# A change to a kernel

A Trainium2 kernel in raw Bass. Each change is traced through the code before it is run; then its result is given, and at the end why.

## The inputs

From the reference program:

~~~python
kernel_name = 'mk_adaln_d1_jaxref_r8_807a4a'
~~~

The reference program's inputs, by name, type and shape:

~~~text
L0_attn_x: float32 [16, 256, 128]
L0_attn_W_Q: float32 [128, 128]
L0_attn_W_K: float32 [128, 128]
L0_attn_W_V: float32 [128, 128]
L0_attn_W_O: float32 [128, 128]
L0_ffn_ln_w: float32 [128]
L0_ffn_Wg: float32 [128, 8]
L0_ffn_bg: float32 [8]
L0_ffn_W1a: float32 [8, 128, 512]
L0_ffn_b1a: float32 [8, 512]
L0_ffn_W1b: float32 [8, 128, 512]
L0_ffn_b1b: float32 [8, 512]
L0_ffn_W2: float32 [8, 512, 128]
L0_ffn_b2: float32 [8, 128]
L0_c: float32 [16, 128]
L0_wmod: float32 [128, 768]
~~~

## The kernel

This version passes the check below. Parts that the changes do not touch are left out, as marked.

~~~python
from contextlib import ExitStack
import numpy as np
import concourse.bass as bass
from concourse import mybir
F32 = mybir.dt.float32
F16 = mybir.dt.float16
BF16 = mybir.dt.bfloat16
I32 = mybir.dt.int32
U32 = mybir.dt.uint32
ALU = mybir.AluOpType
ACT = mybir.ActivationFunctionType
AX = mybir.AxisListType
P = 128
B, S, D = 16, 256, 128
H, DK = 16, 8
E, K, F = 8, 2, 512
NS = S // P
HG = 4
SLOT = P // HG
FB = F // P
TS = 256
NT = (B * S * K + E * (TS - 1)) // TS
REGION = B * S + TS
ROWS = E * REGION + TS
ROWW = D + 4
W_IDX, W_WGT = D, D + 1
NOUT = B * S * K
CHUNK = F // NS
SM_SCALE = float(1.0 / np.sqrt(np.float32(DK)))
EPS_LN = 1e-5
EPS_RMS = float(np.finfo(np.float32).eps)
MASKED = -1e30
C_COS, C_SIN, C_E, C_BASE, C_TOK, C_POW, C_J = 0, 8, 16, 24, 32, 36, 40
NC32 = C_J + NT + 1
class Steps:
    def __init__(self, sem, names):
        self.sem, self.names = sem, names.split()
    def after(self, n, name):
        return times(n, len(self.names), self.names.index(name) + 1)
def times(n, k, c=0):
    m, r, unroll = n
    return m * (unroll * k) + (r * k + c)
def plus(n, by):
    m, r, unroll = n
    return m + (r + by) // unroll, (r + by) % unroll, unroll
def due(count):
    return not isinstance(count, int) or count > 0
def build(nc, x_in, wq, wk, wv, wo, ln_w, wg, bg, w1a, b1a, w1b, b1b, w2, b2, c_in, wmod, const32,
          const16, constb, dummy_in, out):
    ctx = ExitStack()
    with ctx:
        def sb(name, shape, dt=F32):
            return ctx.enter_context(nc.sbuf_tensor(name, shape, dt))
        def sem(name):
            return ctx.enter_context(nc.semaphore(name))
        def steps(name, names):
            return Steps(sem(name), names)
        mod_rows = nc.dram_tensor("mod_rows", [B, 4 * D], F32).ap()
        rows = nc.dram_tensor("expert_rows", [ROWS, ROWW], F32).ap()
        outs = nc.dram_tensor("expert_outs", [NOUT, D], F32).ap()
# ... lines 61 to 73 left out
        shift_in = sb("shift_in", [P, B])
        w_hi = sb("w_hi", [P, 4, D], F16)
        w_lo = sb("w_lo", [P, 4, D], F16)
        wg_sb = sb("wg_sb", [P, E])
# ... lines 78 to 87 left out
        st0 = sb("st0", [P, NS, 6])
        mv0 = sb("mv0", [P, NS, 2])
        ve0 = sb("ve0", [P, NS])
        rstd0 = sb("rstd0", [P, NS])
        xhat0 = sb("xhat0", [P, NS, D])
        ht32 = sb("ht32", [P, S])
# ... lines 94 to 99 left out
        qk_tok = sb("qk_tok", [P, 2, NS, 2 * H, SLOT], F16)
        qk_t = sb("qk_t", [P, 2, 2 * HG, S], F16)
        k_pad = sb("k_pad", [P, 2, H, S], F16)
        nmax = sb("nmax", [P, H, 3])
        q_max = sb("q_max", [P, 2, HG, S], F16)
        v_aug = sb("v_aug", [P, 2, NS, H, SLOT])
        probs = sb("probs", [P, 4, S + P])
        o_t = sb("o_t", [P, 2, HG, S])
        mod_b = sb("mod_b", [P, 2, 4 * D])
        rsum = sb("rsum", [P, NS, H])
# ... lines 110 to 152 left out
        silu_a = sb("silu_a", [P, FB, TS])
        h32 = sb("h32", [P, FB, TS])
        hh = sb("hh", [P, 2, FB, TS], F16)
        hl = sb("hl", [P, 2, FB, TS], F16)
        yb = sb("yb", [P, 2, NS, D])
        y_sb = sb("y_sb", [P, 4, NS, D])
        gb_sb = k_pad[:, 0].rearrange("p h t -> p (h t)").bitcast(F32).rearrange("p (b d) -> p b d", d=D)
        free = we_lo[:].rearrange("p n f -> p (n f)").bitcast(F32)
        def last(start, blocks):
            return free[:, start * NS * D:(start + blocks) * NS * D]
        y_in = last(0, 8).rearrange("p (r s k d) -> p r s k d", s=NS, k=K, d=D)
        ysum = last(8, 4).rearrange("p (r s d) -> p r s d", s=NS, d=D)
        ygate = last(12, 4).rearrange("p (r s d) -> p r s d", s=NS, d=D)
        res = last(16, 4).rearrange("p (r s d) -> p r s d", s=NS, d=D)
        banks = [ctx.enter_context(nc.psum_tensor(f"bank{i}", [P, 512], F32)) for i in range(8)]
        row_bank, col_bank = banks[0:2], banks[2:4]
        o_bank, chain_a, chain_b, tail_bank = banks[4:8]
        chain_a16, chain_b16 = chain_a[:].bitcast(F16), chain_b[:].bitcast(F16)
        c_in_sem, w_in_sem, wmod_in_sem, consts_in = sem("c_in"), sem("w_in"), sem("wmod_in"), sem("consts_in")
        b1_in_sem, dummy_in_sem = sem("b1_in"), sem("dummy_in")
        x_in0, x_in1 = sem("x_in0"), sem("x_in1")
        moe_consts_in = sem("moe_consts_in")
        dummies_out = sem("dummies_out")
        mod_out, gb_in = sem("mod_out"), sem("gb_in")
        init_vec, init_pool = sem("init_vec"), sem("init_pool")
        setup_pe = steps("setup_pe", "c_t w_t mod_t b1_t")
        setup_act = steps("setup_act", "silu w_hi b1")
        setup_vec = steps("setup_vec", "scale shift copied w_lo abs_a abs_b sign_a sign_b sgn_a sgn_b gate_a gate_b plus1")
        wstage_in = [sem("wstage_in0"), sem("wstage_in1")]
        mod_in = [sem("mod_in0"), sem("mod_in1")]
        pad_in = [[[sem(f"pad_in{h}{p}{g}") for g in range(HG)] for p in range(2)] for h in range(2)]
        pe0 = steps("pe0", "x_t proj0 proj1 t0 t1")
        vecn = steps("vecn", "stats0 stats1 aggr0 aggr1 var xhat0 xhat1")
        pooln = steps("pooln", "rstd")
        vec0 = steps("vec0", "cos0 sin0a sin0b cos1 sin1a sin1b hi0 hi1")
        act0 = steps("act0", "h32 h_hi v0 v1 khi0 khi1 ev0 ev1 w_hi")
        pool0 = steps("pool0", "h_lo zero_m turn0 turn1 qlo0 klo0 qlo1 klo1 w_lo")
        rows_ready, max_ready = sem("rows_ready"), sem("max_ready")
        vec1 = steps("vec1", "m0a m1a m0b m1b")
        pe1 = steps("pe1", "ta tb")
        act1 = steps("act1", "v_aug eva evb")
        cols_ready, probs_ready, probs_used, group_saved = sem("cols_ready"), sem("probs_ready"), sem("probs_used"), sem("group_saved")
        pe3a = steps("pe3a", "o0 o1 on_t wo")
        vec3a = steps("vec3a", "rs0 on0 rs1 on1 on_lo gated")
        act3a = steps("act3a", "on_hi")
        pool3a = steps("pool3a", "resid")
        pe3b = steps("pe3b", "xn_t logits")
        vec3b = steps("vec3b", "stats0 stats1 aggr0 aggr1 var xhat0 xhat1 ms xn0 xn1 logits max0 max1 idx0 idx1 idxf chosen member gap")
        act3b = steps("act3b", "sq0 sq1 xn_t xn_hi egap")
        act_place = steps("act_place", "copy")
        pool3b = steps("pool3b", "rstd scaled shifted rms xn_lo")
        pe_rank = steps("pe_rank", "ranks")
        vec_place = steps("vec_place", "rank filled den w1 at w2 pos_f pos_i tok tok_on")
        sent = [sem("sent0"), sem("sent1")]
        table = sem("table")
        padded = sem("padded")
        g_arrived = [sem(f"g_arrived{r}") for r in range(4)]
        named = steps("named", "number weight")
        pe_x = sem("pe_x")
        act_x = sem("act_x")
        pe_ab, act_silu, vec_h, act_hh, vec_hl = sem("pe_ab"), sem("act_silu"), sem("vec_h"), sem("act_hh"), sem("vec_hl")
        pe_y, vec_y, act_y = sem("pe_y"), sem("vec_y"), sem("act_y")
        y_sent = [sem(f"y_sent{r}") for r in range(4)]
        y_back = [sem(f"y_back{r}") for r in range(4)]
        pool_sum, vec_gate, vec_res = sem("pool_sum"), sem("vec_gate"), sem("vec_res")
        out_done = [sem(f"out_done{r}") for r in range(4)]
        TABLE_STEPS = 18
        N_CONST = 3
        N_MOE_CONST = 4
        def number(n):
            return n // 2, n % 2, 2
        def pipeline(eng, iteration):
            def one(i):
                iteration(number(i), *(0 <= i + n < B for n in (-3, -2, -1, 0, 1, 2, 3)))
            for i in range(-3, 5):
                one(i)
            with eng.Fori(2, (B - 3) // 2) as m:
                iteration((m, 1, 2), *[True] * 7)
                iteration((m + 1, 0, 2), *[True] * 7)
            for i in range(B - 3, B + 3):
                one(i)
        def is_first(i, n):
            return isinstance(i[0], int) and times(i, 1) == n
        def tile_number(n):
            return n // 4, n % 4, 4
        def experts_of(eng):
            regs = [eng.alloc_register(f"expert{r}") for r in range(4)]
            before = [eng.alloc_register(f"expert_before{r}") for r in range(2)]
            def read(j):
                m, r, _ = j
                if r == 0:
                    for n in range(2):
                        eng.reg_mov(before[n], regs[2 + n] if due(times(j, 1)) else 0)
                    eng.load(regs, tile_e[0:1, bass.ds(4 * m, 4)])
                known = before + regs
                return [eng.snap(known[2 + r - n], min_val=0, max_val=E - 1) for n in range(3)]
            return read
        def pad_experts(eng, first):
            ends = [eng.alloc_register(f"end{n}") for n in range(4)]
            eng.load(ends, tab_i[0:1, 0, first:first + 4])
            for end in ends:
                v = eng.snap(end, min_val=0, max_val=ROWS - TS)
                eng.dma_start(rows[bass.ds(v, TS), :].rearrange("(s p) w -> p s w", p=P), dummy_sb[:]).then_inc(padded, 16)
        def in_fours(eng, first, end, body):
            start = max(4, (first + 3) // 4 * 4)
            for n in range(first, start):
                body((n // 4, n % 4, 4))
            eights = (end - start) // 8
            with eng.Fori(0, eights) as q:
                for r in range(8):
                    body((2 * q + (start // 4 + r // 4), r % 4, 4))
            for n in range(start + 8 * eights, end):
                body((n // 4, n % 4, 4))
# ... lines 266 to 271 left out
        def _(sp):
# ... lines 273 to 281 left out
            sp.dma_start(b2_sb[:], b2.unsqueeze(0).broadcast_to([P, E, D])).then_inc(moe_consts_in, 16)
            for n, b1 in enumerate((b1a, b1b)):
                sp.dma_start(b1_rows[:, n, :], b1.rearrange("e (c f) -> (e c) f", f=P)).then_inc(b1_in_sem, 16)
            sp.dma_start(dummy_sb[:], dummy_in.rearrange("(s p) w -> p s w", p=P)).then_inc(dummy_in_sem, 16)
            sp.wait_ge(init_pool, 2)
            def iteration(i, placing, routing, closing, s2, s1, s0, norm):
                if is_first(i, -1):
                    sp.wait_ge(setup_vec.sem, len(setup_vec.names))
                    sp.dma_start(mod_rows, mod_sb[:]).then_inc(mod_out, 16)
                    sp.wait_ge(dummy_in_sem, 16)
                    sp.dma_start(rows[E * REGION:, :].rearrange("(s p) w -> p s w", p=P), dummy_sb[:]).then_inc(dummies_out, 16)
                if is_first(i, 0):
                    sp.wait_ge(mod_out, 16)
                if s0:
                    b = plus(i, 2)
                    m, par, _ = b
                    if due(pool0.after(plus(b, -2), "w_lo")):
                        sp.wait_ge(pool0.sem, pool0.after(plus(b, -2), "w_lo"))
                    sp.dma_start(wstage[:, par, 0, :], w1a_v[m, par]).then_inc(wstage_in[par], 16)
                    sp.dma_start(wstage[:, par, 1, :], w1b_v[m, par]).then_inc(wstage_in[par], 16)
                    sp.dma_start(wstage[:, par, 2, :].rearrange("p (c d) -> p c d", d=D), w2_v[m, par]).then_inc(wstage_in[par], 16)
                if s2:
                    m, par, _ = i
                    if due(pool3b.after(plus(i, -2), "shifted")):
                        sp.wait_ge(pool3b.sem, pool3b.after(plus(i, -2), "shifted"))
                    sp.dma_start(mod_b[:, par, :], mod_rows[bass.ds(times(i, 1), 1), :].broadcast_to([P, 4 * D])).then_inc(mod_in[par], 16)
                if s0:
                    b = plus(i, 2)
                    par = b[1]
                    sp.wait_ge(act0.sem, act0.after(b, "ev1"))
                    for half in range(2):
                        if due(times(plus(b, -2), H, 8 * (half + 1))):
                            sp.wait_ge(cols_ready, times(plus(b, -2), H, 8 * (half + 1)))
                        for g in range(HG):
                            at = slice(SLOT * g, SLOT * g + SLOT)
                            heads = k_pad[at, par, :, :].rearrange("p (j g) t -> p j g t", g=HG)[:, 2 * half:2 * half + 2, g, :]
                            sp.dma_start(heads, qk_t[at, par, HG + 2 * half:HG + 2 * half + 2, :]).then_inc(pad_in[half][par][g], 16)
            pipeline(sp, iteration)
            sp.wait_ge(cols_ready, B * H)
            sp.dma_start(gb_sb, mod_rows[:, 3 * D:].unsqueeze(0).broadcast_to([P, B, D])).then_inc(gb_in, 16)
            sp.wait_ge(table, 1)
            pad_experts(sp, 0)
            sp.wait_ge(padded, 16 * E)
            sp.wait_ge(sent[0], 64 * B // 2)
            sp.wait_ge(sent[1], 64 * B // 2)
            sp.wait_ge(dummies_out, 16)
            sp.wait_ge(table, TABLE_STEPS)
            def load(j):
                r = j[1]
                if due(times(plus(j, -4), 1, 1)):
                    sp.wait_ge(pe_x, times(plus(j, -4), 1, 1))
                    sp.nop(nofuse=True)
                    sp.wait_ge(named.sem, named.after(plus(j, -4), "weight"))
                    sp.nop(nofuse=True)
                v = sp.value_load(tile_row[0:1, bass.ds(times(j, 1), 1)], min_val=0, max_val=ROWS - TS)
                sp.dma_start(g_in[:, r, :, :], rows[bass.ds(v, TS), :].rearrange("(s p) w -> p s w", p=P)).then_inc(g_arrived[r], 16)
            in_fours(sp, 0, NT, load)
            for r in range(4):
                sp.wait_ge(y_sent[r], 32 * ((NT - r + 3) // 4))
            back = outs.rearrange("(b s p k) d -> b p s k d", s=NS, p=P, k=K)
            def finish(n):
                m, r, _ = n
                if due(times(plus(n, -4), 1, 1)):
                    sp.wait_ge(pool_sum, times(plus(n, -4), 1, 1))
                sp.dma_start(y_in[:, r], back[times(n, 1)]).then_inc(y_back[r], 16)
            in_fours(sp, 0, B, finish)
            for r in range(4):
                sp.wait_ge(out_done[r], 16 * (B // 4))
        @block.gpsimd
        def _(pool):
            for par in range(2):
                nc.gpsimd.memset(k_pad[:, par].rearrange("p h t -> p (h t)").bitcast(F32), 0.0).then_inc(init_pool, 1)
            nc.gpsimd.memset(v_aug[:], 0.0).then_inc(init_pool, 1)
            pool.wait_ge(init_pool, 3)
            nc.gpsimd.memset(v_aug[:, :, :, :, DK:DK + 1], 1.0).then_inc(init_pool, 1)
            nc.gpsimd.memset(send[:], 0.0).then_inc(init_pool, 1)
            pool.wait_ge(consts_in, 16 * N_CONST)
            pool.wait_ge(init_vec, 2)
            power = c32[:, C_POW:C_POW + NS]
            def send_rows(b, n):
                s, k = n // K, n % K
                pool.wait_ge(vec_place.sem, vec_place.after(b, "tok"))
                pool.wait_ge(act_place.sem, act_place.after(b, "copy"))
                pool.nop(nofuse=True)
                pool.indirect_dma_start(out=rows, out_offset=bass.IndirectOffsetOnAxis(ap=pos_i[:, b[1], s, k:k + 1], axis=0),
                                        in_=send[:, b[1], k, s, :], in_offset=None).then_inc(sent[b[1]], 16)
            def iteration(i, placing, routing, closing, s2, s1, s0, norm):
                bn, b0, ba, bb, bs = plus(i, 3), plus(i, 2), plus(i, -1), plus(i, -2), plus(i, -3)
                if s0:
                    pool.wait_ge(act0.sem, act0.after(b0, "h_hi"))
                    nc.gpsimd.tensor_tensor(ht_lo[:], ht32[:], ht_hi[:], ALU.subtract).then_inc(pool0.sem, 1)
                    if due(pe1.after(plus(b0, -2), "tb")):
                        pool.wait_ge(pe1.sem, pe1.after(plus(b0, -2), "tb"))
                    pool.nop(nofuse=True)
                    nc.gpsimd.memset(qk_tok[:, b0[1], :, 0:H, 3 * DK:3 * DK + 1], 0.0).then_inc(pool0.sem, 1)
                if routing:
                    par = bb[1]
                    pool.wait_ge(vec3b.sem, vec3b.after(bb, "var"))
                    nc.gpsimd.tensor_tensor(rstd3[:], ve3[:], power, ALU.pow).then_inc(pool3b.sem, 1)
                    pool.wait_ge(vec3b.sem, vec3b.after(bb, "xhat1"))
                    nc.gpsimd.tensor_tensor(h_s[:], xhat3[:], mod_b[:, par, 2 * D:3 * D].unsqueeze(1).broadcast_to([P, NS, D]), ALU.mult).then_inc(pool3b.sem, 1)
                    pool.wait_ge(pool3b.sem, pool3b.after(bb, "scaled"))
                    nc.gpsimd.tensor_tensor(h_m[:], h_s[:], mod_b[:, par, D:2 * D].unsqueeze(1).broadcast_to([P, NS, D]), ALU.add).then_inc(pool3b.sem, 1)
                if s0:
                    add_turned(b0, 0)
                    add_turned(b0, 1)
                if routing:
                    pool.wait_ge(vec3b.sem, vec3b.after(bb, "ms"))
                    nc.gpsimd.tensor_tensor(rms[:], ms[:], power, ALU.pow).then_inc(pool3b.sem, 1)
                if s0:
                    low_parts(b0, 0)
                    low_parts(b0, 1)
                if placing:
                    send_rows(bs, 0)
                if placing:
                    send_rows(bs, 1)
                if norm:
                    pool.wait_ge(vecn.sem, vecn.after(bn, "var"))
                    nc.gpsimd.tensor_tensor(rstd0[:], ve0[:], power, ALU.pow).then_inc(pooln.sem, 1)
                if placing:
                    send_rows(bs, 2)
                if routing:
                    pool.wait_ge(act3b.sem, act3b.after(bb, "xn_hi"))
                    words = send[:, bb[1], 0, :, 0:D].bitcast(F16)
                    nc.gpsimd.tensor_tensor(words[:, :, D:2 * D], xn[:], words[:, :, 0:D], ALU.subtract).then_inc(pool3b.sem, 1)
                if closing:
                    pool.wait_ge(vec3a.sem, vec3a.after(ba, "gated"))
                    xs = x_sb[:, bass.ds(times(ba, NS), NS), :]
                    nc.gpsimd.tensor_tensor(xs, xs, gated[:], ALU.add).then_inc(pool3a.sem, 1)
                if placing:
                    send_rows(bs, 3)
                if s0:
                    at = bass.ds(times(b0, CHUNK), CHUNK)
                    pool.wait_ge(act0.sem, act0.after(b0, "w_hi"))
                    nc.gpsimd.tensor_tensor(we_lo[:, :, at], wstage[:, b0[1]], we_hi[:, :, at], ALU.subtract).then_inc(pool0.sem, 1)
            def add_turned(b, s):
                pool.wait_ge(vec0.sem, vec0.after(b, f"sin{s}b"))
                nc.gpsimd.tensor_tensor(turned[:, s], turn_c[:, s], turn_s[:, s], ALU.add).then_inc(pool0.sem, 1)
            def low_parts(b, s):
                slots = qk_tok[:, b[1], s].rearrange("p h (c w) -> p h c w", w=DK)
                pool.wait_ge(vec0.sem, vec0.after(b, f"hi{s}"))
                nc.gpsimd.tensor_tensor(slots[:, 0:H, 1, :], turned[:, s, 0:H], slots[:, 0:H, 0, :], ALU.subtract).then_inc(pool0.sem, 1)
                pool.wait_ge(act0.sem, act0.after(b, f"khi{s}"))
                nc.gpsimd.tensor_tensor(slots[:, H:, 2, :], turned[:, s, H:], slots[:, H:, 0, :], ALU.subtract).then_inc(pool0.sem, 1)
            pipeline(pool, iteration)
            def name_rows(j):
                m, r, _ = j
                pool.wait_ge(g_arrived[r], times((m, 0, 1), 16, 16))
                if due(times((m, 0, 1), 32)):
                    pool.wait_ge(y_sent[r], times((m, 0, 1), 32))
                pool.nop(nofuse=True)
                nc.gpsimd.tensor_copy(number_of[:, r], g_in[:, r, :, W_IDX].bitcast(I32)).then_inc(named.sem, 1)
                nc.gpsimd.tensor_copy(weight_of[:, r], g_in[:, r, :, W_WGT]).then_inc(named.sem, 1)
            def scatter(j, more=True):
                r = j[1]
                if more:
                    name_rows(plus(j, 2))
                pool.wait_ge(act_y, times(j, NS, NS))
                pool.nop(nofuse=True)
                for s in range(NS):
                    pool.indirect_dma_start(out=outs, out_offset=bass.IndirectOffsetOnAxis(ap=number_of[:, r, s:s + 1], axis=0),
                                            in_=y_sb[:, r, s, :], in_offset=None, bounds_check=NOUT - 1, oob_is_err=False).then_inc(y_sent[r], 16)
# ... lines 444 to 448 left out
            def finish(n):
                m, r, _ = n
                pool.wait_ge(y_back[r], times((m, 0, 1), 16, 16))
                if due(times(plus(n, -4), 1, 1)):
                    pool.wait_ge(vec_gate, times(plus(n, -4), 1, 1))
                nc.gpsimd.tensor_tensor(ysum[:, r], y_in[:, r, :, 0, :], y_in[:, r, :, 1, :], ALU.add).then_inc(pool_sum, 1)
            in_fours(pool, 0, B, finish)
        @block.scalar
        def _(act):
# ... lines 458 to 465 left out
            act.wait_ge(setup_pe.sem, 2)
            nc.scalar.activation(w_hi[:], banks[2][:].rearrange("p (n d) -> p n d", d=D), ACT.Copy).then_inc(setup_act.sem, 1)
            act.wait_ge(setup_vec.sem, 2)
            act.wait_ge(init_pool, 4)
            def iteration(i, placing, routing, closing, s2, s1, s0, norm):
                b0, b1, ba, bb, bs = plus(i, 2), plus(i, 1), plus(i, -1), plus(i, -2), plus(i, -3)
                if is_first(i, -1):
                    act.wait_ge(setup_pe.sem, 4)
                    nc.scalar.activation(b1_sb[:], o_bank[:, 0:2 * E * FB].rearrange("p (n c) -> p n c", n=2), ACT.Copy).then_inc(setup_act.sem, 1)
                for k in range(H):
                    if s2:
# ... lines 477 to 479 left out
                        nc.scalar.activation(probs[:, k % 4], col_bank[k % 2][:, 0:S + P], ACT.Exp, scale=SM_SCALE).then_inc(probs_ready, 1)
                        if k % HG == 1 and k > 1:
                            save_group(i, k // HG - 1)
                    if closing and k == 1:
                        save_group(ba, HG - 1)
                    if s2 and k == 1:
                        save_queries(i, 1)
                    if s1:
                        if k == 2:
                            act.wait_ge(act0.sem, act0.after(b1, "v1"))
                            nc.scalar.activation(v_aug[:, b1[1], :, :, 0:DK], v_sb[:, b1[1]].rearrange("p s (h w) -> p s h w", w=DK), ACT.Copy).then_inc(act1.sem, 1)
                        if k == 9:
                            save_queries(b1, 0)
                    if placing and k == 5:
                        act.wait_ge(pool3b.sem, pool3b.after(bs, "xn_lo"))
                        nc.scalar.activation(send[:, bs[1], 1, :, 0:D].bitcast(F16), send[:, bs[1], 0, :, 0:D].bitcast(F16), ACT.Copy).then_inc(act_place.sem, 1)
                    if closing and k == 10:
                        act.wait_ge(pe3a.sem, pe3a.after(ba, "on_t"))
                        nc.scalar.activation(on_hi[:], tail_bank[:, 0:S], ACT.Copy).then_inc(act3a.sem, 1)
                    if routing:
                        if k == 6:
# ... lines 501 to 503 left out
                        if k == 12:
                            act.wait_ge(pe3b.sem, pe3b.after(bb, "xn_t"))
                            nc.scalar.activation(xn_t[:], chain_a[:, 0:S], ACT.Copy).then_inc(act3b.sem, 1)
                        if k == 13:
                            if due(times((bb[0], 0, 1), 64)):
                                act.wait_ge(sent[bb[1]], times((bb[0], 0, 1), 64))
                            nc.scalar.activation(send[:, bb[1], 0, :, 0:D].bitcast(F16)[:, :, 0:D], xn[:], ACT.Copy).then_inc(act3b.sem, 1)
                        if k == 15:
                            act.wait_ge(vec3b.sem, vec3b.after(bb, "gap"))
                            nc.scalar.activation(egap[:], gap[:], ACT.Exp).then_inc(act3b.sem, 1)
                    if s0:
                        if k == 0:
                            act.wait_ge(pe0.sem, pe0.after(b0, "x_t"))
                            at = bass.ds(times(b0, 1), 1)
                            nc.scalar.activation(ht32[:], chain_a[:, 0:S], ACT.Identity, scale=scale_in[:, at], bias=shift_in[:, at]).then_inc(act0.sem, 1)
                            nc.scalar.activation(ht_hi[:], chain_a[:, 0:S], ACT.Identity, scale=scale_in[:, at], bias=shift_in[:, at]).then_inc(act0.sem, 1)
                        if k in (3, 4):
                            t = k - 3
                            act.wait_ge(pe0.sem, pe0.after(b0, f"proj{t}"))
                            nc.scalar.activation(v_sb[:, b0[1], t, :], (chain_b, chain_a)[t][:, 2 * D:3 * D], ACT.Copy).then_inc(act0.sem, 1)
                        if k in (7, 8):
                            t = k - 7
                            act.wait_ge(pool0.sem, pool0.after(b0, f"turn{t}"))
                            slots = qk_tok[:, b0[1], t].rearrange("p h (c w) -> p h c w", w=DK)
                            nc.scalar.activation(slots[:, H:, 0:2, :], turned[:, t, H:].unsqueeze(2).broadcast_to([P, H, 2, DK]), ACT.Copy).then_inc(act0.sem, 1)
                        if k in (10, 12):
                            t = (k - 10) // 2
                            act.wait_ge(pe0.sem, pe0.after(b0, f"t{t}"))
                            half = (chain_a16, chain_b16)[t]
                            nc.scalar.activation(qk_t[:, b0[1], :, P * t:P * t + P], half.rearrange("p (j t) -> p j t", t=P), ACT.Copy).then_inc(act0.sem, 1)
                        if k == 14:
                            act.wait_ge(wstage_in[b0[1]], times((b0[0], 0, 1), 48, 48))
                            nc.scalar.activation(we_hi[:, :, bass.ds(times(b0, CHUNK), CHUNK)], wstage[:, b0[1]], ACT.Copy).then_inc(act0.sem, 1)
            def save_group(b, j):
                act.wait_ge(probs_used, times(b, H, HG * (j + 1)))
                nc.scalar.activation(o_t[:, b[1], j, :], o_bank[:, 0:S], ACT.Copy).then_inc(group_saved, 1)
            def save_queries(b, half):
                act.wait_ge(pe1.sem, pe1.after(b, "t" + "ab"[half]))
                nc.scalar.activation(q_max[:, b[1], 2 * half:2 * half + 2, :], chain_b16[:, 0:2 * S].rearrange("p (j t) -> p j t", t=S), ACT.Copy).then_inc(act1.sem, 1)
            pipeline(act, iteration)
            nc.scalar.preload_act_table(ACT.Silu)
            act.wait_ge(table, 1)
            pad_experts(act, 4)
            act.wait_ge(table, TABLE_STEPS)
            def save_x(j):
                act.wait_ge(pe_x, times(j, 1, 1))
                if due(times(plus(j, -2), FB, FB)):
                    act.wait_ge(pe_ab, times(plus(j, -2), FB, FB))
                nc.scalar.activation(xt[:, j[1] % 2], (chain_a16, chain_b16)[j[1] % 2][:, 0:2 * TS].rearrange("p (h t) -> p h t", t=TS), ACT.Copy).then_inc(act_x, 1)
            def high(j, f):
                act.wait_ge(vec_h, times(j, FB, f + 1))
                if due(times(plus(j, -2), 1, 1)):
                    act.wait_ge(pe_y, times(plus(j, -2), 1, 1))
                nc.scalar.activation(hh[:, j[1] % 2, f], h32[:, f], ACT.Copy).then_inc(act_hh, 1)
            def weigh(j):
                r = j[1]
                if due(times((j[0], 0, 1), 32)):
                    act.wait_ge(y_sent[r], times((j[0], 0, 1), 32))
                act.wait_ge(vec_y, times(j, 1, 1))
                act.wait_ge(named.sem, named.after(j, "weight"))
                for s in range(NS):
                    nc.scalar.activation(y_sb[:, r, s], yb[:, r % 2, s], ACT.Copy, scale=weight_of[:, r, s:s + 1]).then_inc(act_y, 1)
            experts = experts_of(act)
            def tile(j, more=True, finished=True):
# ... lines 568 to 588 left out
            def store(n):
                m, r, _ = n
                act.wait_ge(vec_res, times(n, 1, 1))
                act.dma_start(out_v[times(n, 1)], res[:, r]).then_inc(out_done[r], 16)
            in_fours(act, 0, B, store)
        @block.vector
        def _(vec):
# ... lines 596 to 600 left out
            def statistics(b, vecs, st):
                for s in range(NS):
                    nc.vector.bn_stats(st[:, s], x_sb[:, bass.ds(times(b, NS, s), 1), :].rearrange("p o d -> p (o d)")).then_inc(vecs.sem, 1)
            def moments(b, vecs, st, mv):
                vec.wait_ge(vecs.sem, vecs.after(b, "stats1"))
                vec.nop(nofuse=True)
                for s in range(NS):
                    nc.vector.bn_aggr(mv[:, s], st[:, s]).then_inc(vecs.sem, 1)
            def variance(b, vecs, mv, ve):
                vec.wait_ge(vecs.sem, vecs.after(b, "aggr1"))
                nc.vector.tensor_scalar(ve[:], mv[:, :, 1], EPS_LN, None, ALU.add).then_inc(vecs.sem, 1)
            def normed(b, vecs, pools, mv, rstd, xhat):
                vec.wait_ge(pools.sem, pools.after(b, "rstd"))
                for s in range(NS):
                    nc.vector.tensor_scalar(xhat[:, s], x_sb[:, bass.ds(times(b, NS, s), 1), :].rearrange("p o d -> p (o d)"),
                                            mv[:, s, 0:1], rstd[:, s:s + 1], ALU.subtract, ALU.mult).then_inc(vecs.sem, 1)
            def turn(b, s):
                qk = (chain_b, chain_a)[s][:, 0:2 * D].rearrange("p (h w) -> p h w", w=DK)
                w = DK // 2
                vec.wait_ge(act0.sem, act0.after(b, f"v{s}"))
                halves = (chain_b, chain_a)[s][:, 0:2 * D].rearrange("p (h w) -> p h w", w=w)
                nc.vector.tensor_tensor(turn_c[:, s].rearrange("p h (u w) -> p (h u) w", w=w), halves,
                                        cos[:, s].unsqueeze(1).broadcast_to([P, 4 * H, w]), ALU.mult).then_inc(vec0.sem, 1)
                sn = sin[:, s].unsqueeze(1).broadcast_to([P, 2 * H, w])
                nc.vector.scalar_tensor_tensor(out=turn_s[:, s, :, 0:w], in0=qk[:, :, w:], scalar=-1.0, in1=sn, op0=ALU.mult, op1=ALU.mult).then_inc(vec0.sem, 1)
                nc.vector.tensor_tensor(turn_s[:, s, :, w:], qk[:, :, 0:w], sn, ALU.mult).then_inc(vec0.sem, 1)
            def high_queries(b, s):
                vec.wait_ge(pool0.sem, pool0.after(b, f"turn{s}"))
                slots = qk_tok[:, b[1], s].rearrange("p h (c w) -> p h c w", w=DK)
                nc.vector.tensor_copy(slots[:, 0:H, 0:3:2, :], turned[:, s, 0:H].unsqueeze(2).broadcast_to([P, H, 2, DK])).then_inc(vec0.sem, 1)
            def max_of(b, k):
                vec.wait_ge(rows_ready, times(b, H, k + 1))
                nc.vector.tensor_reduce(nmax[:, k], row_bank[k % 2][:, 0:3 * P].rearrange("p (c t) -> p c t", t=P), AX.X, ALU.max, negate=True).then_inc(max_ready, 1)
            def place_max(b, half):
                vec.wait_ge(max_ready, times(b, H, 8 * (half + 1)))
                heads = slice(8 * half, 8 * half + 8)
                nc.vector.tensor_copy(qk_tok[:, b[1], 0, heads, 3 * DK], nmax[:, heads, 0]).then_inc(vec1.sem, 1)
                nc.vector.tensor_tensor(qk_tok[:, b[1], 1, heads, 3 * DK], nmax[:, heads, 1], nmax[:, heads, 2], ALU.min).then_inc(vec1.sem, 1)
            def divide(b, s):
                vec.wait_ge(pe3a.sem, pe3a.after(b, f"o{s}"))
                o = tail_bank[:].rearrange("p (h w) -> p h w", w=SLOT)
                nc.vector.reciprocal(rsum[:, s], o[:, :, DK]).then_inc(vec3a.sem, 1)
                vec.wait_ge(vec3a.sem, vec3a.after(b, f"rs{s}"))
                nc.vector.tensor_tensor(o_n[:, s].rearrange("p (h w) -> p h w", w=DK), o[:, :, 0:DK],
                                        rsum[:, s].unsqueeze(2).broadcast_to([P, H, DK]), ALU.mult).then_inc(vec3a.sem, 1)
            def low_out(b):
                vec.wait_ge(act3a.sem, act3a.after(b, "on_hi"))
                nc.vector.tensor_tensor(on_lo[:], tail_bank[:, 0:S], on_hi[:], ALU.subtract).then_inc(vec3a.sem, 1)
            def gate_out(b):
                m, par, _ = b
                vec.wait_ge(pe3a.sem, pe3a.after(b, "wo"))
                vec.wait_ge(mod_in[par], times((m, 0, 1), 16, 16))
                nc.vector.tensor_tensor(gated[:], tail_bank[:, 0:S].rearrange("p (s d) -> p s d", d=D),
                                        mod_b[:, par, 0:D].unsqueeze(1).broadcast_to([P, NS, D]), ALU.mult).then_inc(vec3a.sem, 1)
            def mean_square(b):
                vec.wait_ge(act3b.sem, act3b.after(b, "sq1"))
                nc.vector.tensor_scalar(ms[:], ssum[:], 1.0 / D, EPS_RMS, ALU.mult, ALU.add).then_inc(vec3b.sem, 1)
            def scale_norm(b):
                vec.wait_ge(pool3b.sem, pool3b.after(b, "rms"))
                for s in range(NS):
                    nc.vector.scalar_tensor_tensor(out=xn[:, s], in0=h_m[:, s], scalar=rms[:, s:s + 1], in1=lnw_sb[:], op0=ALU.mult, op1=ALU.mult).then_inc(vec3b.sem, 1)
# ... lines 662 to 709 left out
                if k == 10:
                    vec.wait_ge(vec_place.sem, vec_place.after(b, "tok"))
                    nc.vector.tensor_scalar(tok[:], tok[:], float(S * K), None, ALU.add).then_inc(vec_place.sem, 1)
            def iteration(i, placing, routing, closing, s2, s1, s0, norm):
                bn, b0, b1, ba, bb, bs = plus(i, 3), plus(i, 2), plus(i, 1), plus(i, -1), plus(i, -2), plus(i, -3)
                if is_first(i, -2):
                    set_up()
                if is_first(i, 0):
                    vec.wait_ge(moe_consts_in, 16 * N_MOE_CONST)
                for k in range(H):
                    if s1:
                        max_of(b1, k)
                        if k == 7:
                            place_max(b1, 0)
                    if s0:
                        if k in (5, 6):
                            turn(b0, k - 5)
                        if k in (7, 8):
                            high_queries(b0, k - 7)
                    if closing:
                        if k == 4:
                            divide(ba, 0)
                        if k == 8:
                            divide(ba, 1)
                        if k == 11:
                            low_out(ba)
                        if k == 14:
                            gate_out(ba)
                    if norm:
                        if k == 10:
                            if is_first(bn, 0):
                                vec.wait_ge(x_in0, 16)
                            if is_first(bn, 2):
                                vec.wait_ge(x_in1, 16)
                            statistics(bn, vecn, st0)
                        if k == 11:
                            moments(bn, vecn, st0, mv0)
                        if k == 12:
                            variance(bn, vecn, mv0, ve0)
                        if k == 14:
                            normed(bn, vecn, pooln, mv0, rstd0, xhat0)
                    if routing:
                        if k == 0:
                            vec.wait_ge(pool3a.sem, pool3a.after(bb, "resid"))
                            statistics(bb, vec3b, st3)
                        if k == 1:
                            moments(bb, vec3b, st3, mv3)
                        if k == 3:
                            normed(bb, vec3b, pool3b, mv3, rstd3, xhat3)
                        if k == 7:
                            mean_square(bb)
                        if k == 9:
                            scale_norm(bb)
                        if k >= 13:
                            route(bb, k - 13)
                    if placing:
                        place(bs, k)
                    if routing and k == 1:
                        variance(bb, vec3b, mv3, ve3)
                if s1:
                    place_max(b1, 1)
            def set_up():
                vec.wait_ge(setup_pe.sem, 3)
                nc.vector.tensor_scalar(scale_in[:], banks[1][:, B:2 * B], 1.0, None, ALU.add).then_inc(setup_vec.sem, 1)
                nc.vector.tensor_copy(shift_in[:], banks[1][:, 0:B]).then_inc(setup_vec.sem, 1)
                nc.vector.tensor_copy(mod_sb[:], banks[3][0:B, :]).then_inc(setup_vec.sem, 1)
                vec.wait_ge(setup_act.sem, 2)
                nc.vector.tensor_tensor(w_lo[:], banks[2][:].rearrange("p (n d) -> p n d", d=D), w_hi[:], ALU.subtract).then_inc(setup_vec.sem, 1)
                gate = mod_sb[:].rearrange("p (g d) -> p g d", d=D)
                vec.wait_ge(setup_vec.sem, 4)
# ... lines 780 to 833 left out
            def low(j, f):
                vec.wait_ge(act_hh, times(j, FB, f + 1))
                nc.vector.tensor_tensor(hl[:, j[1] % 2, f], h32[:, f], hh[:, j[1] % 2, f], ALU.subtract).then_inc(vec_hl, 1)
            experts = experts_of(vec)
            def tile(j, finished=True):
# ... lines 839 to 841 left out
                for f in range(FB):
                    vec.wait_ge(act_silu, times(j, FB, f + 1))
                    if due(times(plus(j, -1), FB, f + 1)):
                        vec.wait_ge(vec_hl, times(plus(j, -1), FB, f + 1))
                    nc.vector.scalar_tensor_tensor(out=h32[:, f], in0=banks[f][:, TS:2 * TS], scalar=b1_sb[:, 1, bass.ds(e * FB + f, 1)],
                                                   in1=silu_a[:, f], op0=ALU.add, op1=ALU.mult).then_inc(vec_h, 1)
                    if f >= 2:
# ... lines 849 to 852 left out
            def bias_out(j, e):
                vec.wait_ge(pe_y, times(j, 1, 1))
                if due(times(plus(j, -2), NS, NS)):
                    vec.wait_ge(act_y, times(plus(j, -2), NS, NS))
                y = (o_bank, tail_bank)[j[1] % 2]
                nc.vector.tensor_tensor(yb[:, j[1] % 2], y[:, 0:NS * D].rearrange("p (s d) -> p s d", d=D),
                                        b2_sb[:, bass.ds(e, 1), :].broadcast_to([P, NS, D]), ALU.add).then_inc(vec_y, 1)
# ... lines 860 to 866 left out
            def finish(n):
                m, r, _ = n
                vec.wait_ge(pool_sum, times(n, 1, 1))
                nc.vector.tensor_tensor(ygate[:, r], ysum[:, r], gb_sb[:, bass.ds(times(n, 1), 1), :].broadcast_to([P, NS, D]), ALU.mult).then_inc(vec_gate, 1)
                vec.wait_ge(vec_gate, times(n, 1, 1))
                if due(times((m, 0, 1), 16)):
                    vec.wait_ge(out_done[r], times((m, 0, 1), 16))
                nc.vector.tensor_tensor(res[:, r], ygate[:, r], x_sb[:, bass.ds(times(n, NS), NS), :], ALU.add).then_inc(vec_res, 1)
            in_fours(vec, 0, B, finish)
        @block.tensor
        def _(pe):
            mm = nc.tensor.matmul
            def halves(o, l_hi, l_lo, r_hi, r_lo, start=True, stop=True):
                mm(o, l_hi, r_hi, start=start, stop=False, skip_group_check=True)
                mm(o, l_hi, r_lo, start=False, stop=False, skip_group_check=True)
                return mm(o, l_lo, r_hi, start=False, stop=stop, skip_group_check=True)
# ... lines 883 to 892 left out
            mm(banks[3][0:B, :], silu_c[:], wmod_sb[:, 2 * D:6 * D], start=True, stop=True).then_inc(setup_pe.sem, 1)
            pe.wait_ge(consts_in, 16 * N_CONST)
            pe.wait_ge(init_vec, 2)
            def turn_biases():
                pe.wait_ge(b1_in_sem, 32)
                for n in range(2):
                    t = nc.tensor.transpose(o_bank[:, E * FB * n:E * FB * (n + 1)], b1_rows[:, n, :], ident32[0:E * FB, 0:E * FB])
                t.then_inc(setup_pe.sem, 1)
            def project(b, s):
                at = slice(P * s, P * s + P)
                o = (chain_b, chain_a)[s][:, 0:3 * D]
                halves(o, ht_hi[:, at], ht_lo[:, at], w_hi[:, 0:3, :].rearrange("p n d -> p (n d)"), w_lo[:, 0:3, :].rearrange("p n d -> p (n d)")).then_inc(pe0.sem, 1)
            def turn_tile(b, s):
                o = (chain_a16, chain_b16)[s]
                tok_q = qk_tok[:, b[1], s].rearrange("p (j g) w -> p j (g w)", g=HG)
                for j in range(2 * HG):
                    t = nc.tensor.transpose(o[:, P * j:P * j + P], tok_q[:, j, :], ident16)
                t.then_inc(pe0.sem, 1)
            def turn_max(b, half):
                for j in range(2):
                    for s in range(NS):
                        q = qk_tok[:, b[1], s].rearrange("p (j g) w -> p j (g w)", g=HG)[:, 2 * half + j, :]
                        t = nc.tensor.transpose(chain_b16[:, S * j + P * s:S * j + P * s + P], q, ident16)
                t.then_inc(pe1.sem, 1)
            def masks(o, mask):
                diagonal = o[:, 0:4 * P].rearrange("p (c t) -> p c t", t=2 * P)[:, :, 0:P]
                return mm(diagonal, ident16, mask.unsqueeze(1).broadcast_to([P, 2, P]), start=False, stop=True, skip_group_check=True)
            def scores_by_query(b, k):
                j, par = k // HG, b[1]
                if k % 8 < HG:
                    pe.wait_ge(pad_in[k // 8][par][k % HG], times((b[0], 0, 1), 16, 16))
                if due(times(b, H, k - 1)):
                    pe.wait_ge(max_ready, times(b, H, k - 1))
                o = row_bank[k % 2]
                mm(o[:, 0:P], qk_t[:, par, j, 0:P], k_pad[:, par, k, 0:P], start=True, stop=False, skip_group_check=True)
                mm(o[:, P:3 * P], qk_t[:, par, j, P:], k_pad[:, par, k, :], start=False, stop=False, skip_group_check=True)
                masks(o, mask_q).then_inc(rows_ready, 1)
            def scores_by_key(b, k):
                j, par = k // HG, b[1]
                if k % 8 == 0:
                    pe.wait_ge(act1.sem, act1.after(b, "ev" + "ab"[k // 8]))
                if due(times(b, H, k - 1)):
                    pe.wait_ge(probs_ready, times(b, H, k - 1))
                o = col_bank[k % 2]
                mm(o[:, 0:S], k_pad[:, par, k, 0:P], q_max[:, par, j, :], start=True, stop=False, skip_group_check=True)
                mm(o[:, S:S + P], k_pad[:, par, k, P:], q_max[:, par, j, P:], start=False, stop=False, skip_group_check=True)
                masks(o, mask_k).then_inc(cols_ready, 1)
            def values(b, k):
                g, par = k % HG, b[1]
                if g == 0:
                    if due(times(b, HG, k // HG)):
                        pe.wait_ge(group_saved, times(b, HG, k // HG))
                pe.wait_ge(probs_ready, times(b, H, k + 1))
                at = slice(SLOT * g, SLOT * g + SLOT)
                mm(o_bank[at, 0:S], v_aug[:, par, 0, k, :], probs[:, k % 4, 0:S], start=True, stop=False, skip_group_check=True)
                mm(o_bank[at, P:S], v_aug[:, par, 1, k, :], probs[:, k % 4, S:], start=False, stop=True, skip_group_check=True).then_inc(probs_used, 1)
            def out_rows(b, s):
                if s == 0:
                    pe.wait_ge(group_saved, times(b, HG, HG))
                    if due(vec_place.after(plus(b, -2), "filled")):
                        pe.wait_ge(vec_place.sem, vec_place.after(plus(b, -2), "filled"))
                else:
                    pe.wait_ge(vec3a.sem, vec3a.after(b, "on0"))
                for j in range(HG):
                    t = nc.tensor.transpose(tail_bank[:, P * j:P * j + P], o_t[:, b[1], j, P * s:P * s + P], ident32[:])
                t.then_inc(pe3a.sem, 1)
            def ranks(b):
                pe.wait_ge(vec3b.sem, vec3b.after(b, "member"))
                two = member[:].rearrange("p s e -> p (s e)")
                mm(tail_bank[:, 0:2 * E], before16, two, start=True, stop=False, skip_group_check=True)
                mm(tail_bank[:, E:2 * E], ones16, member[:, 0], start=False, stop=False, skip_group_check=True)
                mm(tail_bank[:, 2 * E:3 * E], ones16, member[:, 0], start=False, stop=False, skip_group_check=True)
                mm(tail_bank[:, 2 * E:3 * E], ones16, member[:, 1], start=False, stop=True, skip_group_check=True).then_inc(pe_rank.sem, 1)
            def iteration(i, placing, routing, closing, s2, s1, s0, norm):
                b0, b1, ba, bb, bs = plus(i, 2), plus(i, 1), plus(i, -1), plus(i, -2), plus(i, -3)
                if is_first(i, -1):
# ... lines 969 to 972 left out
                for k in range(H):
# ... lines 974 to 977 left out
                    if k < 2 and closing:
                        values(ba, H - 2 + k)
                    if k % HG == 3 and s2:
                        values(i, k - 3)
                    if k >= 2 and k % HG != 2 and s2:
                        values(i, k - 2)
                    if k == 0 and placing:
# ... lines 985 to 987 left out
                    if k == 1 and s2:
                        pe.wait_ge(vec1.sem, vec1.after(i, "m1b"))
                        if s1:
                            pe.wait_ge(act0.sem, act0.after(b1, "ev1"))
                        turn_max(i, 1)
                    if k == 9 and s1:
# ... lines 994 to 999 left out
                    if closing:
# ... lines 1001 to 1009 left out
                        if k == 13:
                            pe.wait_ge(vec3a.sem, vec3a.after(ba, "on_lo"))
                            for s in range(NS):
                                at = slice(P * s, P * s + P)
                                t = halves(tail_bank[:, at], on_hi[:, at], on_lo[:, at], w_hi[:, 3], w_lo[:, 3], start=(s == 0))
                            t.then_inc(pe3a.sem, 1)
                    if s0:
                        if k == 0:
                            pe.wait_ge(vecn.sem, vecn.after(b0, "xhat1"))
                            if due(act0.after(plus(b0, -1), "ev0")):
                                pe.wait_ge(act0.sem, act0.after(plus(b0, -1), "ev0"))
                            if placing:
                                pe.wait_ge(vec3b.sem, vec3b.after(bs, "logits"))
# ... lines 1023 to 1025 left out
                        if k == 3:
                            if is_first(i, -2):
                                pe.wait_ge(setup_vec.sem, 4)
                            pe.wait_ge(pool0.sem, pool0.after(b0, "h_lo"))
                            if due(act0.after(plus(b0, -1), "ev1")):
                                pe.wait_ge(act0.sem, act0.after(plus(b0, -1), "ev1"))
                            if s2:
                                pe.wait_ge(act1.sem, act1.after(i, "evb"))
# ... lines 1034 to 1045 left out
                    if routing:
                        if k == 12:
                            pe.wait_ge(act0.sem, act0.after(b0 if s0 else number(B - 1), "ev0"))
                            if due(vec3b.after(plus(bb, -1), "logits")):
                                pe.wait_ge(vec3b.sem, vec3b.after(plus(bb, -1), "logits"))
# ... lines 1051 to 1061 left out
            def turn_rows(j):
                r = j[1]
                pe.wait_ge(g_arrived[r], times((j[0], 0, 1), 16, 16))
                if due(times(plus(j, -2), 1, 1)):
                    pe.wait_ge(act_x, times(plus(j, -2), 1, 1))
                o = (chain_a16, chain_b16)[r % 2]
                for h in range(2):
                    for s in range(NS):
                        words = g_in[:, r, s, 0:D].bitcast(F16)
                        t = nc.tensor.transpose(o[:, TS * h + P * s:TS * h + P * s + P], words[:, D * h:D * h + D], ident16)
                t.then_inc(pe_x, 1)
# ... lines 1073 to 1105 left out
            def tile_and_last(j, more=True):
                e, last = hidden(j, more)
                project_out(plus(j, -1), last)
                return e
# ... lines 1110 to 1130 left out
    after = p[None, :] > p[:, None]
# ... lines 1132 to 1135 left out
_INS = ['L0_attn_x', 'L0_attn_W_Q', 'L0_attn_W_K', 'L0_attn_W_V', 'L0_attn_W_O', 'L0_ffn_ln_w', 'L0_ffn_Wg', 'L0_ffn_bg',
        'L0_ffn_W1a', 'L0_ffn_b1a', 'L0_ffn_W1b', 'L0_ffn_b1b', 'L0_ffn_W2', 'L0_ffn_b2', 'L0_c', 'L0_wmod']
def kernel(**inputs):
# ... lines 1139 to 1147 left out
    for name, a in named:
        arrays[f"in_{name}_dram"] = a
        args.append(nc.dram_tensor(f"in_{name}_dram", a.shape, _mybir.dt.from_np(a.dtype), kind="ExternalInput").ap())
    o = nc.dram_tensor("out_0_dram", (B, S, D), F32, kind="ExternalOutput").ap()
# ... lines 1152 to 1155 left out
~~~

## The check

Each version is built for the chip and then run in the instruction-level simulator with its race detector on. The run must end, and the outputs must be finite and agree with the reference within bounds. A version can fail by a data race, a semaphore race, a deadlock, NaN or inf, wrong values, a read of memory that it has not written, or a refusal by the build. The simulator fills memory that was never written with NaN and refuses most reads of bytes that still belong to an earlier tile.

## Change 1, to the kernel above

~~~diff
--- before.py
+++ after.py
@@ -185,7 +185,7 @@
         vecn = steps("vecn", "stats0 stats1 aggr0 aggr1 var xhat0 xhat1")
         pooln = steps("pooln", "rstd")
         vec0 = steps("vec0", "cos0 sin0a sin0b cos1 sin1a sin1b hi0 hi1")
-        act0 = steps("act0", "h32 h_hi v0 v1 khi0 khi1 ev0 ev1 w_hi")
+        act0 = steps("act0", "h32 h_hi v0 v1 khi0 khi1 ev0 ev1_keys ev1 w_hi")
         pool0 = steps("pool0", "h_lo zero_m turn0 turn1 qlo0 klo0 qlo1 klo1 w_lo")
         rows_ready, max_ready = sem("rows_ready"), sem("max_ready")
         vec1 = steps("vec1", "m0a m1a m0b m1b")
@@ -308,7 +308,7 @@
                 if s0:
                     b = plus(i, 2)
                     par = b[1]
-                    sp.wait_ge(act0.sem, act0.after(b, "ev1"))
+                    sp.wait_ge(act0.sem, act0.after(b, "ev1_keys"))
                     for half in range(2):
                         if due(times(plus(b, -2), H, 8 * (half + 1))):
                             sp.wait_ge(cols_ready, times(plus(b, -2), H, 8 * (half + 1)))
@@ -530,7 +530,12 @@
                             t = (k - 10) // 2
                             act.wait_ge(pe0.sem, pe0.after(b0, f"t{t}"))
                             half = (chain_a16, chain_b16)[t]
-                            nc.scalar.activation(qk_t[:, b0[1], :, P * t:P * t + P], half.rearrange("p (j t) -> p j t", t=P), ACT.Copy).then_inc(act0.sem, 1)
+                            half = half.rearrange("p (j t) -> p j t", t=P)
+                            if t == 0:
+                                nc.scalar.activation(qk_t[:, b0[1], :, 0:P], half, ACT.Copy).then_inc(act0.sem, 1)
+                            else:
+                                nc.scalar.activation(qk_t[:, b0[1], HG:, P:], half[:, HG:], ACT.Copy).then_inc(act0.sem, 1)
+                                nc.scalar.activation(qk_t[:, b0[1], 0:HG, P:], half[:, 0:HG], ACT.Copy).then_inc(act0.sem, 1)
                         if k == 14:
                             act.wait_ge(wstage_in[b0[1]], times((b0[0], 0, 1), 48, 48))
                             nc.scalar.activation(we_hi[:, :, bass.ds(times(b0, CHUNK), CHUNK)], wstage[:, b0[1]], ACT.Copy).then_inc(act0.sem, 1)
@@ -736,17 +741,17 @@
                         if k == 14:
                             gate_out(ba)
                     if norm:
-                        if k == 10:
+                        if k == 7:
                             if is_first(bn, 0):
                                 vec.wait_ge(x_in0, 16)
                             if is_first(bn, 2):
                                 vec.wait_ge(x_in1, 16)
                             statistics(bn, vecn, st0)
-                        if k == 11:
+                        if k == 8:
                             moments(bn, vecn, st0, mv0)
+                        if k == 9:
+                            variance(bn, vecn, mv0, ve0)
                         if k == 12:
-                            variance(bn, vecn, mv0, ve0)
-                        if k == 14:
                             normed(bn, vecn, pooln, mv0, rstd0, xhat0)
                     if routing:
                         if k == 0:
~~~

### Trace

1. The hunks in order.
 - `act0` gains `ev1_keys` before `ev1`, so it has ten names instead of nine.
 - SP's wait before the `k_pad` DMAs moves from `ev1` to `ev1_keys`.
 - ACT's second copy out of PSUM into `qk_t` is split: slots `HG:` first (`ev1_keys`), then slots `0:HG` (`ev1`). It touches `chain_b16` and `qk_t`.
 - In the Vector stream, the norm steps for `bn` move: statistics 10→7, moments 11→8, variance 12→9, normed 14→12. They write `st0`, `mv0`, `ve0` and `xhat0` and raise `vecn`.

2. Does the count stay consistent? `after` is computed from `len(self.names)` and `names.index(name) + 1`, so item 0 now has `ev0`=7, `ev1_keys`=8, `ev1`=9, `w_hi`=10. ACT's increments per item are h32, h_hi, v0, v1, khi0, khi1, one copy at k=10, two at k=12, and one at k=14: ten in all. For item 1 `ev1_keys` is 18. The order of the names matches the order of issue. All printed waits use names, so the renumbering closes.

3. Are the new operands legal? `half` becomes `[P, 8, 128]` fp16 over a 2 KiB bank. `half[:, HG:]` is `[P, 4, 128]`, starting 1024 bytes into the bank, and the destination `qk_t[:, par, 4:, 128:]` is `[P, 4, 128]`. These are ScalarE reads of PSUM at element alignment and writes to SBUF. The two pieces cover the same 8 × 128 columns as before. Legal.

4. Do the SP DMAs see complete keys? They read `qk_t[at, par, HG + 2 * half:HG + 2 * half + 2, :]`, that is slots 4 to 7, all 256 columns. Columns 0 to 127 come from the t=0 copy (count 7) and columns 128 to 255 of slots 4 to 7 from the new first copy (count 8). The semaphore is fed by ACT alone, a strict FIFO queue. Waiting for 8 on item 0 covers both writes, so the DMA source is complete.

5. Who reads slots 0 to 3, columns 128 to 255, and what do those readers wait for? The printed reader is `scores_by_query`: `mm(o[:, P:3 * P], qk_t[:, par, j, P:], k_pad[:, par, k, :], ...)` with `j = k // HG`. For k=0 the slot read is j=0, columns 128 to 255. Exactly those bytes are written by the second new copy, `qk_t[:, b0[1], 0:HG, P:]`, which raises `act0` to 9 for item 0.
 The function's own waits are `pad_in[k // 8][par][k % HG]` for k=0 to 3 and 8 to 11, and `max_ready`. There is no wait on `act0` inside it. Before the change `pad_in` carried the order: ACT `ev1` (both halves of all slots) → SP wait → DMA → `pad_in` → PE. Now SP waits only for 8, so `pad_in` says nothing about count 9.

6. Does some other PE wait close it? Take the first trip, i=-1, where b1=0 and s1 holds. The calls of `scores_by_query` are in left-out lines; `max_of(b1, k)` runs at every k from 0 and needs `rows_ready` of 16·0+k+1, so the scores for k=0 have to be issued in the k loop in step with it, and the likely place is lines 974 to 977, at the head of the k body.
 - The printed `pe.wait_ge(act0.sem, act0.after(b1, "ev1"))` sits at k=1 under `if k == 1 and s2`. At i=-1 s2 is false, so it does not run.
 - The wait `act0.after(plus(b0, -1), "ev1")`, with b0=1, is for item 0, but it is at k=3, after the scores for k=0, 1 and 2 if those follow the loop.
 - At k=0 the printed wait under s0 is for `ev0` of item 0, count 7, which is too low.
 - `max_ready` is not due for k=0 (-1) or k=1 (0). For k=2 it is 1, from the Vector engine's reduction of row bank 0, which itself depends on PE.
 - `values(ba, ...)` needs closing, false at i=-1, so no `probs_ready` wait is available.
 - Lines 969 to 972, between `if is_first(i, -1):` and the k loop, are left out. The printed `turn_biases` waits only on `b1_in_sem`; nothing printed there needs ACT's query copy.
 So on the printed lines no chain leads from the second copy to PE's first reads.

7. Could the timing hide it? A DMA has a fixed cost near 2 µs by the Trainium skill's DMA page, while a 512-element ACTIVATE takes 186 + 0.833·512 ≈ 613 ns. So the copy probably lands before PE reads. That gives likely right values, yet it is a delay and not an order: nothing prevents ACT's second copy from being late, and a race detector judges ordering by semaphores. The values are not the first thing to suffer; the missing edge is.

8. Does a middle trip differ? With s2 true, `scores_by_key(i, 0)` waits for `probs_ready` of 16i-1, the exp of k=14 in the previous iteration, which ACT issues after the k=12 copies. If that call precedes the query scores, the order returns indirectly; if it follows, the gap stays at k=0. The left-out order decides middle trips only. Trip i=-1 has no such wait in either order.

9. Do PSUM reads stay protected? `turn_max` overwrites `chain_b16`, and `project(b0, 0)` overwrites `chain_b`. Both are guarded by printed waits for `ev1`, the last of the split copies. Closed.

10. The norm moves: is `xhat0` overwritten too early? `normed(bn)` at k=12 writes what PE transposed at k=0 for `b0`. The Vector engine at k=5 runs `turn(b0, 0)`, which waits for `v0`; ACT issues v0 after waiting for `x_t`. So the read is over before k=12. `ve0` is rewritten at k=9, after the previous `normed` waited for `rstd`. Closed.

11. Can the earlier `normed` deadlock with Pool? Pool's `rstd` follows `low_parts` (Vector hi at k=7, 8; ACT khi at k=7, 8) and `send_rows` 0 and 1, which need `tok`; the printed wait for `tok` is at Vector k=10. ACT's copy at k=5 needs `xn_lo` from Pool's previous trip. All of it is issued by Vector before k=12, and ACT through k=8 needs PE scores whose `max_ready` counts Vector has already given. No cycle appears in the printed lines; `place` is partly left out.

12. Weighing. The norm move, the counts and the DMA sources hold. The split removes the only order between ACT's query copy at k=12 and PE's first `scores_by_query` reads in trip i=-1, on the same SBUF bytes. Unless an unseen line in 969 to 972 happens to wait, the forecast is a data race reported on `qk_t`.

Verdict before the run: it fails with a data race (chance of passing: 9 in 100).

### Result

The version failed with a data race.

~~~text
RaceCondition: Single-core race (core 0)
READ(qk_t) without proper synchronization with prior op WRITE(qk_t) which is Activation instruction #15, but this READ is only synchronized with Activation instructions through #14.
Prior Instruction I-1786 : ACT Activation out=[dt.float16@qk_t_set+128:[[4096, 128], [256, 4], [1, 128]]] in=[dt.float16@bank6_set:[[1024, 128], [1, 512]], 0, 1, 0] func=ActivationFunctionType.Copy  update:S[act0]++1
Current Instruction I-6905 :  PE Matmult out=[dt.float32@bank0_set+128:[[512, 128], [1, 256]]] in=[dt.float16@k_pad_set:[[8192, 128], [1, 256]], dt.float16@qk_t_set+128:[[4096, 128], [1, 128]]] start_tensor_calc=False stop_tensor_calc=False tile_size=(128, 128) tile_position=(0, 0) 
~~~

## Trying a fix

Steps 5 and 6 found this: Activation #15 is the second split copy, `qk_t` slots 0 to 3 from column 128; Matmult I-6905 reads slot 0 there into bank0+128, ordered only through #14, `ev1_keys`. PE needs its own `ev1` wait at k=0, leaving SP's early DMAs.

~~~diff
--- before.py
+++ after.py
@@ -925,4 +925,6 @@
             def scores_by_query(b, k):
                 j, par = k // HG, b[1]
+                if k == 0:
+                    pe.wait_ge(act0.sem, act0.after(b, "ev1"))
                 if k % 8 < HG:
                     pe.wait_ge(pad_in[k // 8][par][k % HG], times((b[0], 0, 1), 16, 16))
~~~

The wait names count 9 of item 0 and its like for each later item, so every query read of the item follows both copies. ACT needs only PE's `t1` transposes of that item, issued a trip earlier, and `pad_in` formerly implied the same order, so no new cycle is expected. The remaining risk is a fault of the earlier norm steps against left-out lines, which the first report could have hidden; the printed chains there close. Chance of passing: 90 in 100.

The patched version passed the check.

The run confirms that PE's `ev1` wait closes the race; it was not run on a chip. The patch cures the fault and keeps SP's early DMAs, but the first matmul of head 0, whose `qk_t` bytes `ev0` covers, waits too. The norm moves were not tested alone. "ACT needs only PE's `t1` transposes" is false: before that copy ACT's queue also waits, for one, on Pool's `turn1`. The code shows no other place to mend.

## Why change 1 failed

The deciding rule is the message's: a read is ordered after another engine's writes through the instructions whose counts its waits cover, and no further. In the passing kernel one copy wrote all eight slots before the increment that SP awaited, so the pad DMAs' semaphore carried the queries' order as well as the keys'. A chip has the hazard too: the Trainium skill's architecture page calls unsynced concurrent access to one memory a real hazard. The DMA's fixed cost probably hides it in most runs (not run).

The trace in hindsight. The real cause was reached; steps 5 and 6 decided it. Step 8 is false in "With s2 true, `scores_by_key(i, 0)` waits": at i=0 the count is 16·0−1 = −1, so nothing is due. Its 16i−1 holds from i=1. Step 8 is also false in "if it follows, the gap stays at k=0" and in "The left-out order decides middle trips only": from i=1 the printed `values` call for head 13, at k=15 of the trip before, has already waited for the exp of head 13, which ACT issues after its k=12 copies, so the read is ordered either way. Steps 6 and 8 rested on left-out lines for where PE calls the scores, and step 11 partly on `place`. The first result settles that no unseen wait ordered this pair. The patched version passed with the norm steps where change 1 put them, so the check found neither the early overwrite that step 10 excluded nor the deadlock that step 11 excluded. Step 7's timing stays not run.

To carry over. When a copy is split so that a DMA can start on its first part, list every reader of the second part and check whether its only order ran through that DMA's semaphore.
